# Four-layer graph network with edge gathers, attention and scatter-add aggregation

A Trainium2 kernel in raw Bass, and a series of changes to it. Each change is traced through the code, then its result is given.

The kernel runs four message-passing layers over edge groups of 640 edges and, after each layer, a node stage over chunks of 512 columns. The sync engine loads edge indices and attributes into four ring slots, and the GPSIMD engine gathers source rows and, in layer 3, scatter-adds into `back`. The tensor engine builds edge terms and window sums in PSUM; the scalar and vector engines evacuate them, form messages, normalise, and add the sums into `S`. Ring slots are handed on through per-slot semaphores such as `idx_loaded`, `gathered` and `slot_free`, while `retired` and `index_ready` order the reuse of `comb` and `back_idx`. A flag computed at the start selects a narrow or a wide form of every engine's program.

## The inputs

The reference program's inputs, by name, type and shape:

~~~text
x: float32 [12500, 32]
src: int32 [400000]
dst: int32 [400000]
edge_attr_16: float32 [400000, 16]
edge_attr_3: float32 [400000, 3]
edge_attr_32: float32 [400000, 32]
edge_attr_4: float32 [400000, 4]
edge_attr_5: float32 [400000, 5]
edge_weight1: float32 [400000, 1]
L0_gnn_W1: float32 [32, 64]
L0_gnn_b1: float32 [64]
L0_gnn_W2: float32 [64, 256]
L0_gnn_b2: float32 [256]
L0_gnn_si_w0: float32 [8, 8]
L0_gnn_si_w1: float32 [8, 8]
L1_gnn_W: float32 [6, 8, 8]
L2_gnn_w1_W: float32 [32, 32]
L2_gnn_w1_b: float32 [32]
L2_gnn_w2_W: float32 [32, 32]
L2_gnn_w2_b: float32 [32]
L2_gnn_a: float32 [1, 32]
L3_gnn_W1f: float32 [80, 64]
L3_gnn_b1f: float32 [64]
L3_gnn_W2f: float32 [64, 32]
L3_gnn_b2f: float32 [32]
L3_gnn_W1b: float32 [80, 64]
L3_gnn_b1b: float32 [64]
L3_gnn_W2b: float32 [64, 32]
L3_gnn_b2b: float32 [32]
L3_gnn_W1n: float32 [64, 64]
L3_gnn_b1n: float32 [64]
L3_gnn_W2n: float32 [64, 32]
L3_gnn_b2n: float32 [32]
~~~

## The kernel

This version passes the check below. Parts that the changes do not touch are left out, as marked.

~~~python
import math
from contextlib import ExitStack
import concourse.bass as bass
from concourse import mybir
F32 = mybir.dt.float32
I32 = mybir.dt.int32
ALU = mybir.AluOpType
ACT = mybir.ActivationFunctionType
AX = mybir.AxisListType
P = 128
T = 5
E = P * T
HALF = E // 2
W = 64
RING = 4
CH = 512
NB = CH // P
BIG = 1.0e30
EPS = 1e-5
LAYERS = 4
class Turn:
    def __init__(self, i, c, groups):
# ... lines 23 to 26 left out
    def near(self, d):
        return Turn(self.i, self.c + d, self.groups)
    def ring(self, layer):
        n = layer * self.groups + self.c
        slot = n % RING
        earlier = (layer * self.groups - slot + RING - 1) // RING
        return slot, self.i + n // RING, self.i + n // RING - earlier
def graph_kernel(nc, a, out):
    N = a["x"].shape[0]
    G = a["src"].shape[0] // E
    C = a["xT"].shape[1] // CH
    NT = C * CH
    NW = -(-N // W)
    NW += NW % 2
    DUMP = NT
    assert NW * W <= NT and G * E == a["src"].shape[0]
    ctx = ExitStack()
    with ctx:
        def sb(name, shape, dt=F32):
            return ctx.enter_context(nc.sbuf_tensor(name, shape, dt))
        def sem(name):
            return ctx.enter_context(nc.semaphore(name))
        def sems(name, n=RING):
            return [sem(f"{name}{i}") for i in range(n)]
        def dram(name, shape, dt=F32):
            return nc.dram_tensor(name, shape, dt, kind="Internal").ap()
        rows = [a["x"], dram("rows1", [NT, 32]), dram("rows2", [NT, 34]), dram("rows3", [NT, 32])]
        WIDTH = [32, 32, 34, 32]
# ... lines 55 to 59 left out
        S = sb("S", [P, NT])
        AREA = max(NT, 12 * E + 64)
        arena = sb("arena", [P, AREA])
        M = arena[0:33, 0:NT]
# ... lines 64 to 113 left out
        GP = 125 if G % 125 == 0 else 1
        GA = G // GP
        span_in = pen[:, :].bitcast(I32)
        gmin = sb("gmin", [P, 3, GA])
        chunk = sb("chunk", [97, CH])
        yc = sb("yc", [P, NB, 32])
        sq = sb("sq", [P, NB, 32])
        stat = sb("stat", [P, 6, NB])
        xn = sb("xn", [P, NB, 34])
        hs = sb("hs", [P, NB, 33])
        xTs = sb("xTs", [96, CH])
        proj_sb = sb("proj_sb", [P, NB * P])
        flow = sb("flow", [64, CH])
        nh = sb("nh", [65, CH])
        back_in = sb("back_in", [P, T, NB, 32])
        x3 = sb("x3", [P, NB, 32])
        ident = sb("ident", [P, P])
# ... lines 131 to 141 left out
        wall = sb("wall", [48, 8])
        mix = sb("mix", [P, 2, 32])
        att = sb("att", [32, 33])
        a_col = sb("a_col", [32, 1])
        nu = sb("nu", [P, 33])
        lin2 = sb("lin2", [97, 32])
        proj = sb("proj", [96, P])
        rest3 = sb("rest3", [48, P])
        b13 = sb("b13", [P, 1])
        w23 = sb("w23", [P, 64])
        b23 = sb("b23", [1, 64])
        ones = sb("ones", [1, P])
        zrow = sb("zrow", [1, HALF])
        w1n = sb("w1n", [64, 64])
        b1n = sb("b1n", [64, 1])
        w2n = sb("w2n", [65, 32])
        eps = sb("eps", [P, 1])
        zeros = sb("zeros", [64, CH])
        ps = ctx.enter_context(nc.psum_tensor("ps", [P, 8 * 512], F32))
        def bank(b, n=512):
            return ps[:, b * 512:b * 512 + n]
        const_in = sem("const_in")
        const_ready = sem("const_ready")
        weights_mm = sem("weights_mm")
# ... lines 166 to 179 left out
        weighed, msg3_ready = sem("weighed"), sem("msg3_ready")
        agg_mm = sems("agg_mm", LAYERS)
        added = sems("added", LAYERS)
        hid_mm, hid_act = sem("hid_mm"), sem("hid_act")
        w_mm, prods = sem("w_mm"), sem("prods")
        agg_out, mix_mm = sem("agg_out"), sem("mix_mm")
        waits_passed = sem("waits_passed")
        logit_mm, max_ready, bcast_mm = sem("logit_mm"), sem("max_ready"), sem("bcast_mm")
        expo_ready, exp_done = sem("expo_ready"), sem("exp_done")
        diff_ready, scale_done = sem("diff_ready"), sem("scale_done")
        srcT_mm, srcT_out = sem("srcT_mm"), sem("srcT_out")
        onehotT_ready, win_mm, pre_mm, pre_act = sem("onehotT_ready"), sem("win_mm"), sem("pre_mm"), sem("pre_act")
        lin_mm, same_ready, comb_mm = sem("lin_mm"), sem("same_ready"), sem("comb_mm")
        index_ready, retired = sem("index_ready"), sem("retired")
        scattered = sems("scattered", T)
        chunk_copied, y_mm, centered, var_ready = sem("chunk_copied"), sem("y_mm"), sem("centered"), sem("var_ready")
        std_ready, xn_ready, table_written = sem("std_ready"), sem("xn_ready"), sem("table_written")
        xt_mm, xt_copied = sem("xt_mm"), sem("xt_copied")
        logit_written, proj_mm, proj_out, proj_written = sem("logit_written"), sem("proj_mm"), sem("proj_out"), sem("proj_written")
        tr_mm, hs_ready, hs_mm, hs_out = sem("tr_mm"), sem("hs_ready"), sem("hs_mm"), sem("hs_out")
        back_in_ld, back_mm, flow_ready, nh_mm, nh_ready = sem("back_in_ld"), sem("back_mm"), sem("flow_ready"), sem("nh_mm"), sem("nh_ready")
        x3_used = sem("x3_used")
        out_written = sem("out_written")
        def groups(eng, lo, hi, body):
            n = (hi - lo) // RING
            if n:
                with eng.Fori(0, n) as i:
                    for c in range(lo, lo + RING):
                        body(Turn(i, c, G))
            for g in range(lo + n * RING, hi):
                body(Turn(0, g, G))
        def windows(eng, turn, body):
            with eng.Fori(0, NW) as w:
                body(turn.g * NW + w, w * W)
        def chunks(eng, stage, body, hi=C):
            with eng.Fori(0, hi) as c:
                body(c, c + stage * C)
        def standing(eng):
            eng.sem_inc(waits_passed, 1)
        def wait_used(eng, turn, layer):
            slot, lap, _ = turn.ring(layer)
            eng.wait_ge(slot_free[slot], lap + 1)
        def steps(wide):
            return G * NW if wide else G
        block = ctx.enter_context(nc.Block())
# ... lines 225 to 227 left out
        def per_edge(name, g):
            return a[name].rearrange("(g p t) c -> g p (t c)", p=P, t=T)[bass.ds(g, 1), :, :].rearrange("o p f -> (o p) f")
        def table_rows(table, c, width):
            return table[bass.ds(c * CH, CH), 0:width].rearrange("(b p) f -> p b f", p=P)
        CONSTS = []
        def sp_program(sp, wide):
            def index_load(turn, layer):
                slot, lap, _ = turn.ring(layer)
                sp.wait_ge(gathered[slot], lap * (16 * T))
                if layer == 3:
                    sp.wait_ge(slot_free[slot], lap)
                sp.dma_start(idx[:, slot, :], src_g[bass.ds(turn.g, 1), :, :].rearrange("o p t -> (o p) t"))\
                  .then_inc(idx_loaded[slot], 16)
                sp.wait_ge(slot_free[slot], lap)
                return slot
            def layer0(turn):
                slot = index_load(turn, 0)
                sp.dma_start(featT[0:32, slot, :], a["featT"][:, bass.ds(turn.g * E, E)]).then_inc(attrs[0][slot], 16)
                sp.dma_start(sh[:, slot, 0:T * 4], per_edge("edge_attr_4", turn.g)).then_inc(attrs[0][slot], 16)
            def layer1(turn):
# ... lines 248 to 251 left out
            def window_rows(dst, table, node, done):
                sp.dma_start(dst, table[bass.ds(node, W), :]).then_inc(done, 16)
            def layer2(turn):
                slot = index_load(turn, 2)
                sp.dma_start(dst_row[:, slot, :], dst_tp[bass.ds(turn.g, 1), :].to_broadcast([W, E])).then_inc(attrs[2][slot], 16)
                if not wide:
                    base = sp.value_load(base_i[0:1, bass.ds(turn.g, 1)], min_val=0, max_val=N - 1)
# ... lines 259 to 264 left out
            def layer3(turn):
                slot = index_load(turn, 3)
                sp.dma_start(dst_row[:, slot, :], dst_tp[bass.ds(turn.g, 1), :].to_broadcast([W, E])).then_inc(attrs[3][slot], 16)
                sp.dma_start(src_row[:, slot, :], src_tp[bass.ds(turn.g, 1), :].to_broadcast([P, E])).then_inc(attrs[3][slot], 16)
                sp.dma_start(stack[32:48, slot, :], a["attrT"][:, bass.ds(turn.g * E, E)]).then_inc(attrs[3][slot], 16)
                if not wide:
                    base = sp.value_load(base_i[0:1, bass.ds(turn.g, 1)], min_val=0, max_val=N - 1)
# ... lines 272 to 278 left out
                def body(c, n):
                    sp.wait_ge(xn_ready, n + 1)
                    sp.dma_start(table_rows(rows[stage + 1], c, WIDTH[stage + 1]), xn[:, :, 0:WIDTH[stage + 1]])\
                      .then_inc(table_written, 16)
                    if stage == 1:
                        sp.dma_start(target_logit[bass.ds(c * CH, CH), :].rearrange("(b p) o -> p (b o)", p=P), stat[:, 5, :],
                                     allow_slow_non_contiguous=True)\
                          .then_inc(logit_written, 16)
                    if stage == 2:
                        sp.wait_ge(proj_out, c + 1)
                        sp.dma_start(projected[bass.ds(c * CH, CH), :].rearrange("(b p) f -> p b f", p=P),
                                     proj_sb[:, :].rearrange("p (b f) -> p b f", b=NB)).then_inc(proj_written, 16)
# ... lines 291 to 309 left out
            def store_out(c, size):
# ... lines 311 to 315 left out
                if size % P:
                    left = size % P
                    sp.dma_start(out[bass.ds(c * CH + full * P, left), :], xn[0:left, full, 0:32]).then_inc(out_written, 16)
            whole = N // CH
            if whole:
# ... lines 321 to 331 left out
        def _(sp):
            def c(dst, src, slow=False):
                CONSTS.append(1)
                sp.dma_start(dst, src, allow_slow_non_contiguous=slow).then_inc(const_in, 16)
# ... lines 336 to 357 left out
            c(wall[:, :], a["L1_gnn_W"].rearrange("c i o -> (c i) o"))
            c(att[:, 0:32], a["L2_gnn_w2_W"])
            c(att[:, 32:33], a["L2_gnn_w2_b"].rearrange("a o -> o a"))
            c(a_col[:, :], a["L2_gnn_a"].rearrange("a o -> o a"))
            c(lin2[64:96, :], a["w1_WT"])
            c(lin2[96:97, :], a["L2_gnn_w1_b"])
            c(lin2[0:32, :], a["w2_WT"])
            c(lin2[32:33, :], a["L2_gnn_w2_b"])
            c(proj[64:96, 0:64], a["L3_gnn_W1f"][0:32, :])
            c(proj[64:96, 64:128], a["L3_gnn_W1b"][32:64, :])
            c(rest3[0:32, 0:64], a["L3_gnn_W1f"][32:64, :])
            c(rest3[0:32, 64:128], a["L3_gnn_W1b"][0:32, :])
            c(rest3[32:48, 0:64], a["L3_gnn_W1f"][64:80, :])
            c(rest3[32:48, 64:128], a["L3_gnn_W1b"][64:80, :])
# ... lines 372 to 400 left out
            with sp.If(is_wide == 0):
                sp_program(sp, False)
            with sp.Else():
                sp_program(sp, True)
        def pool_program(pool, wide):
            def gather(layer):
                def body(turn):
                    slot, lap, _ = turn.ring(layer)
                    pool.wait_ge(idx_loaded[slot], lap * 16 + 16)
                    pool.wait_ge(slot_free[slot], lap)
                    standing(pool)
                    w = WIDTH[layer]
                    for t in range(T):
                        pool.indirect_dma_start(xs[:, slot, t * w:(t + 1) * w], None, rows[layer][:, :],
                                                bass.IndirectOffsetOnAxis(ap=idx[:, slot, t:t + 1], axis=0))\
                            .then_inc(gathered[slot], 16)
                return body
            def scatter(turn):
                for t in range(T):
                    pool.wait_ge(scattered[t], turn.g * 16)
                pool.wait_ge(index_ready, turn.g + 1)
                wait_used(pool, turn, 3)
                pool.sem_inc(retired, 1)
                slot = turn.ring(3)[0]
                for t in range(T):
                    pool.indirect_dma_start(back[t][:, :], bass.IndirectOffsetOnAxis(ap=back_idx[:, slot, t:t + 1], axis=0),
                                            comb[:, slot, t * 32:(t + 1) * 32], None, compute_op=ALU.add)\
                        .then_inc(scattered[t], 16)
            for layer in range(3):
                if layer:
                    pool.wait_ge(table_written, 16 * C * layer)
                groups(pool, 0, G, gather(layer))
            pool.wait_ge(table_written, 16 * C * 3)
            pool.wait_ge(back_zero, 16 * T)
            pool.sem_inc(retired, RING - 2)
            lead = 2
# ... lines 437 to 444 left out
        @block.gpsimd
        def _(pool):
            pool.memset(S[:, :], 0.0).then_inc(zeroed, 1)
            pool.wait_ge(flag_ready, 1)
            is_wide = pool.value_load(narrow_i[0:1, 0:1], min_val=0, max_val=1)
            with pool.If(is_wide == 0):
                pool_program(pool, False)
            with pool.Else():
                pool_program(pool, True)
        def pe_program(pe, wide):
# ... lines 455 to 457 left out
            def hidden0(turn):
# ... lines 459 to 461 left out
                for h in range(2):
                    pe.matmul(hid_ps[h][0:64, :], w1[:, :], featT[0:32, slot, h * HALF:(h + 1) * HALF],
                              start=True, stop=True).then_inc(hid_mm, 1)
            def weights0(turn, first=False):
                for j, tiles in enumerate(((0, 1), (2, 3), (4,))):
                    pe.wait_ge(hid_act, turn.g * 2 + (1 if j == 0 else 2))
# ... lines 468 to 485 left out
                def body(turn):
                    hidden0(turn.near(1))
                    weights0(turn)
                    p = turn.near(-1)
                    agg0(p, p.g, p.c % 2, p.c % 2)
# ... lines 491 to 495 left out
            else:
                def body(turn, first=False):
                    hidden0(turn)
                    weights0(turn, first)
                    windows(pe, turn, lambda s, node: agg0(turn, s, turn.c % 2, 0))
# ... lines 501 to 511 left out
                def body(c, n):
                    pe.wait_ge(chunk_copied, n + 1)
                    pe.wait_ge(centered, n)
                    for b in range(NB):
                        last = pe.matmul(y_ps[:, b * 32:(b + 1) * 32], chunk[0:96, b * P:(b + 1) * P], weights[:, :],
                                         start=True, stop=True)
                    last.then_inc(y_mm, 1)
                    to_features(n)
# ... lines 520 to 531 left out
            def mix1(s):
                pe.wait_ge(agg_out, s + 1)
                pe.wait_ge(added[1], s)
                pe.matmul(mix_ps, mix[:, 0, :], agg_sb[:, 0:W], start=True, stop=False)
                pe.matmul(mix_ps, mix[0:120, 1, :], agg_sb[0:120, W:2 * W], start=False, stop=True).then_inc(mix_mm, 1)
            if not wide:
                agg1(Turn(0, 0, G), 0, 0, 0)
                def body(turn):
                    mix1(turn.near(-1).g)
                    agg1(turn, turn.g, turn.c % 2, turn.c % 2)
# ... lines 542 to 544 left out
                def body(turn):
                    def window(s, node):
                        agg1(turn, s, turn.c % 2, 0)
                        mix1(s)
                    windows(pe, turn, window)
# ... lines 550 to 555 left out
            def logits(turn, s, mslot):
                slot, lap, _ = turn.ring(2)
                pe.wait_ge(gathered[slot], lap * (16 * T) + 16 * T)
                pe.wait_ge(max_ready, s)
                for t in range(T):
# ... lines 561 to 574 left out
            def body(turn):
                if not wide:
                    logits(turn, turn.g, 0)
                    spread_max(turn.g, turn.c % 2)
                    attend(turn.g)
                else:
                    def window(s, node):
                        logits(turn, s, 0)
                        spread_max(s, 0)
                        attend(s)
                    windows(pe, turn, window)
            groups(pe, 0, G, body)
            def attention_nodes(c, n):
# ... lines 588 to 593 left out
                pe.wait_ge(hs_ready, c + 1)
                pe.wait_ge(hs_out, c)
                for b in range(NB):
                    last = pe.matmul(bank(1)[0:33, b * P:(b + 1) * P], hs[:, b, :], ident[:, :], start=True, stop=True)
                last.then_inc(hs_mm, 1)
                pe.wait_ge(hs_out, c + 1)
                pe.wait_ge(centered, n)
                for b in range(NB):
                    last = pe.matmul(y_ps[:, b * 32:(b + 1) * 32], chunk[0:97, b * P:(b + 1) * P], lin2[:, :],
                                     start=True, stop=True)
                last.then_inc(y_mm, 1)
                to_features(n)
                pe.wait_ge(xt_copied, n + 1)
                pe.wait_ge(proj_out, c)
                for b in range(NB):
                    last = pe.matmul(bank(2)[:, b * P:(b + 1) * P], xTs[64:96, b * P:(b + 1) * P], proj[64:96, :],
# ... lines 610 to 617 left out
            def srcT(turn):
                slot, lap, _ = turn.ring(3)
                pe.wait_ge(gathered[slot], lap * (16 * T) + 16 * T)
                pe.wait_ge(srcT_out, turn.g)
                for t in range(T):
# ... lines 623 to 625 left out
            def pre(turn):
# ... lines 627 to 633 left out
                for h in range(2):
                    cols = slice(h * HALF, (h + 1) * HALF)
                    pe.matmul(pre_ps[h], rest3[:, :], stack[0:48, slot, cols], start=True, stop=False)
                    if not wide:
                        pe.matmul(pre_ps[h], awin[:, slot, :], pen[:, cols], start=False, stop=True).then_inc(pre_mm, 1)
                if wide:
                    def window(s, node):
# ... lines 641 to 646 left out
                    for h in range(2):
                        pe.matmul(pre_ps[h], ones[:, :], zrow[:, :], start=False, stop=True).then_inc(pre_mm, 1)
            def second(turn):
                pe.wait_ge(pre_act, turn.g * 2 + 2)
# ... lines 651 to 655 left out
            def fwd_agg(turn, s):
                pe.wait_ge(onehot_ready[3], s + 1)
                pe.wait_ge(added[3], s)
                for t in range(T):
                    last = pe.matmul(fwd_ps, msg3[:, t, 0:32], onehot[:, 0, t, :], start=(t == 0), stop=(t == T - 1))
                last.then_inc(agg_mm[3], 1)
            def combine(turn):
                pe.wait_ge(msg3_ready, turn.g + 1)
                wait_used(pe, turn.near(-1), 3)
                standing(pe)
                if not wide:
                    fwd_agg(turn, turn.g)
                else:
                    windows(pe, turn, lambda s, node: fwd_agg(turn, s))
                pe.wait_ge(same_ready, turn.g + 1)
                for t in range(T):
                    last = pe.matmul(comb_ps[:, t * 32:(t + 1) * 32], same[:, t, :], msg3[:, t, 32:64], start=True, stop=True)
                last.then_inc(comb_mm, 1)
            t0 = Turn(0, 0, G)
            srcT(t0)
            def body(turn):
                pre(turn)
                srcT(turn.near(1))
                second(turn)
                combine(turn)
# ... lines 681 to 685 left out
            def flow_nodes(c, n):
# ... lines 687 to 689 left out
                    for t in range(T):
                        last = pe.matmul(bank(0)[32:64, b * P:(b + 1) * P], back_in[:, t, b, :], ident[:, :],
                                         start=(t == 0), stop=(t == T - 1))
                last.then_inc(back_mm, 1)
                pe.wait_ge(flow_ready, c + 1)
                pe.wait_ge(nh_ready, c)
                standing(pe)
                pe.matmul(bank(1)[0:64, :], w1n[:, :], flow[:, :], start=True, stop=True).then_inc(nh_mm, 1)
                pe.wait_ge(nh_ready, c + 1)
                pe.wait_ge(centered, n)
                for b in range(NB):
                    last = pe.matmul(y_ps[:, b * 32:(b + 1) * 32], nh[:, b * P:(b + 1) * P], w2n[:, :], start=True, stop=True)
                last.then_inc(y_mm, 1)
            chunks(pe, 3, flow_nodes)
        @block.tensor
        def _(pe):
            pe.wait_ge(const_in, 16 * len(CONSTS))
            pe.wait_ge(const_ready, 2)
            for k in range(4):
                last = pe.matmul(bank(0)[:, k * 8:k * 8 + 8], wsel_r[:, k, :], wall[:, :], start=True, stop=True)
            pe.matmul(bank(1)[:, 0:33], a_col[:, 0:1].to_broadcast([32, P]), att[:, :], start=True, stop=True)\
              .then_inc(weights_mm, 1)
            pe.wait_ge(const_ready, 3)
            pe.wait_ge(flag_ready, 1)
            is_wide = pe.value_load(narrow_i[0:1, 0:1], min_val=0, max_val=1)
            with pe.If(is_wide == 0):
                pe_program(pe, False)
            with pe.Else():
                pe_program(pe, True)
        def act_program(act, wide):
# ... lines 720 to 725 left out
            def copy_chunk(c, n, top):
                act.wait_ge(y_mm, n)
                act.activation(chunk[0:top, :], S[0:top, bass.ds(c * CH, CH)], ACT.Copy).then_inc(chunk_copied, 1)
            def std(n):
                act.wait_ge(var_ready, n + 1)
                act.activation(stat[:, 2, :], stat[:, 1, :], ACT.Sqrt, bias=eps[:, :], scale=1.0 / 32).then_inc(std_ready, 1)
            def features(c, n, extra=False):
                act.wait_ge(xt_mm, n + 1)
                if extra:
                    act.wait_ge(proj_mm, c)
                    act.activation(xTs[64:96, :], bank(7)[64:96, :], ACT.Copy)
                act.activation(S[64:96, bass.ds(c * CH, CH)], bank(7)[64:96, :], ACT.Copy).then_inc(xt_copied, 1)
            def simple(layer):
                def body(c, n):
                    copy_chunk(c, n, 96)
                    std(n)
                    features(c, n)
                act.wait_ge(added[layer], steps(wide))
                chunks(act, layer, body)
            act.wait_ge(xT_in, 16)
            simple(0)
            def out1(s):
                act.wait_ge(agg_mm[1], s + 1)
                act.wait_ge(mix_mm, s)
                act.activation(agg_sb[:, 0:W], bank(0)[:, 0:W], ACT.Copy)
                act.activation(agg_sb[0:120, W:2 * W], bank(1)[0:120, 0:W], ACT.Copy).then_inc(agg_out, 1)
            def body(turn):
                if not wide:
                    out1(turn.g)
                else:
                    windows(act, turn, lambda s, node: out1(s))
# ... lines 757 to 767 left out
                def body(turn):
                    exp_scales(turn.near(-1).g)
                    exp_edges(turn.g)
# ... lines 771 to 773 left out
                def body(turn):
                    def window(s, node):
                        exp_edges(s)
                        exp_scales(s)
                    windows(act, turn, window)
                groups(act, 0, G, body)
            def attention_nodes(c, n):
                copy_chunk(c, n, 96)
                act.wait_ge(hs_mm, c + 1)
                act.activation(chunk[0:33, :], bank(1)[0:33, :], ACT.Copy).then_inc(hs_out, 1)
                std(n)
                features(c, n, True)
                act.wait_ge(proj_mm, c + 1)
                act.wait_ge(proj_written, c * 16)
                act.activation(proj_sb[:, :], bank(2), ACT.Copy).then_inc(proj_out, 1)
            act.wait_ge(added[2], steps(wide))
            chunks(act, 2, attention_nodes)
            def srcT(turn):
                slot, lap, _ = turn.ring(3)
                act.wait_ge(srcT_mm, turn.g + 1)
                act.wait_ge(slot_free[slot], lap)
                act.activation(stack[0:32, slot, :], ps[0:32, 0:E], ACT.Copy).then_inc(srcT_out, 1)
            def relu3(turn):
                act.wait_ge(lin_mm, turn.g)
# ... lines 798 to 801 left out
            def relu_out(turn):
                act.wait_ge(lin_mm, turn.g + 1)
                act.wait_ge(comb_mm, turn.g)
                act.activation(msg3[:, :, :], bank(4)[:, 0:T * 64], ACT.Relu).then_inc(msg3_ready, 1)
            def comb_out(turn):
                act.wait_ge(comb_mm, turn.g + 1)
                act.wait_ge(index_ready, turn.g + 1)
                act.wait_ge(retired, turn.g)
                slot = turn.ring(3)[0]
                act.activation(comb[:, slot, :], bank(5)[:, 0:T * 32], ACT.Copy).then_inc(slot_free[slot], 1)
            srcT(Turn(0, 0, G))
            def body(turn):
                relu3(turn)
                srcT(turn.near(1))
                relu_out(turn)
                comb_out(turn)
# ... lines 818 to 822 left out
            def flow_nodes(c, n):
                act.wait_ge(back_mm, c + 1)
                act.wait_ge(nh_mm, c)
                act.activation(flow[0:32, :], S[0:32, bass.ds(c * CH, CH)], ACT.Copy)
                act.activation(flow[32:64, :], bank(0)[32:64, :], ACT.Copy).then_inc(flow_ready, 1)
                act.wait_ge(nh_mm, c + 1)
                act.wait_ge(y_mm, n)
# ... lines 830 to 834 left out
        def _(act):
            act.wait_ge(const_in, 16 * len(CONSTS))
            act.wait_ge(const_ready, 3)
            act.wait_ge(flag_ready, 1)
            is_wide = act.value_load(narrow_i[0:1, 0:1], min_val=0, max_val=1)
            with act.If(is_wide == 0):
                act_program(act, False)
            with act.Else():
                act_program(act, True)
        def dve_program(v, wide):
# ... lines 845 to 849 left out
            def base_of(g):
                return v.value_load(base_i[0:1, bass.ds(g, 1)], min_val=0, max_val=N - 1)
            def add(layer, s, node, rows_, psum, done=None):
                v.wait_ge(agg_mm[layer] if done is None else done, s + 1)
                win = S[0:rows_, bass.ds(node, W)]
                v.tensor_tensor(win, psum, win, ALU.add).then_inc(added[layer], 1)
                v.drain()
            def wide_start(turn):
# ... lines 858 to 866 left out
            def products0(turn, first=False):
                slot, lap, local = turn.ring(0)
                v.wait_ge(gathered[slot], lap * (16 * T) + 16 * T)
                v.wait_ge(attrs[0][slot], local * 32 + 32)
                x = xs[:, slot, 0:T * 32].rearrange("p (t f) -> p t f", t=T)
# ... lines 872 to 886 left out
                                    x[:, lo:hi, 0:8].unsqueeze(3).to_broadcast([P, n, 8, 8]), ALU.mult)
                    v.tensor_tensor(pC[:, lo:hi, :, :, :],
                                    w_ps[:, lo:hi, 192:256].rearrange("p t (i o) -> p t i o", o=8).unsqueeze(2)
                                    .to_broadcast([P, n, 3, 8, 8]),
                                    vs[:, lo:hi, :, :].unsqueeze(4).to_broadcast([P, n, 3, 8, 8]), ALU.mult)\
                     .then_inc(prods, 1)
                v.drain()
                if wide:
                    v.wait_ge(agg_mm[0], turn.g * NW)
                elif not first:
                    v.wait_ge(agg_mm[0], turn.g - 1)
                msg = msg0[:, turn.c % 2, :, :]
                v.tensor_reduce(msg[:, :, 0:8], pA[:, :, :, :].rearrange("p t i o -> p t o i"), AX.X, ALU.add)
                v.tensor_reduce(mB[:, :, :], pB[:, :, :, :].rearrange("p t i o -> p t o i"), AX.X, ALU.add)
                v.tensor_reduce(msg[:, :, 32:56].rearrange("p t (m o) -> p t m o", m=3),
                                pC[:, :, :, :, :].rearrange("p t m i o -> p t m o i"), AX.X, ALU.add)
                v.drain()
                last = v.tensor_tensor(msg[:, :, 8:32].rearrange("p t (o m) -> p t o m", m=3),
                                       mB[:, :, :].unsqueeze(3).to_broadcast([P, T, 8, 3]),
                                       h[:, :, 1:4].unsqueeze(2).to_broadcast([P, T, 8, 3]), ALU.mult)
                last.then_inc(slot_free[slot], 1)
            agg0_ps = bank(5)[0:56, 0:W]
            def narrow_onehot(layer, turn, first=False):
                if not first:
                    v.wait_ge(agg_mm[layer], turn.g - 1)
                one_hot(turn.c % 2, rel_of(turn)).then_inc(onehot_ready[layer], 1)
            if not wide:
                t0 = Turn(0, 0, G)
                narrow_onehot(0, t0, True)
                products0(t0, True)
                def body(turn):
                    narrow_onehot(0, turn)
                    products0(turn)
                    p = turn.near(-1).g
                    add(0, p, base_of(p), 56, agg0_ps)
                groups(v, 1, G, body)
                add(0, G - 1, base_of(G - 1), 56, agg0_ps)
            else:
                def body(turn):
                    products0(turn)
                    wide_start(turn)
                    def window(s, node):
                        one_hot(0, wrel[:, :]).then_inc(onehot_ready[0], 1)
                        add(0, s, node, 56, agg0_ps)
                        wide_next()
                    windows(v, turn, window)
                groups(v, 0, G, body)
            y_ps = bank(6)[:, 0:NB * 32].rearrange("p (b f) -> p b f", b=NB)
            def clear(c, n):
                v.wait_ge(chunk_copied, n + 1)
                v.tensor_scalar(S[0:64, bass.ds(c * CH, CH)], zeros[:, :], 0.0, None, ALU.add)
            def layer_norm(n, y):
                v.tensor_reduce(stat[:, 0, :], y, AX.X, ALU.add)
                v.drain()
                v.tensor_scalar(stat[:, 3, :], stat[:, 0, :], -1.0 / 32, None, ALU.mult)
                v.drain()
                v.tensor_tensor(yc[:, :, :], y, stat[:, 3, :].unsqueeze(2).to_broadcast([P, NB, 32]), ALU.add).then_inc(centered, 1)
                v.drain()
                v.tensor_tensor(sq[:, :, :], yc[:, :, :], yc[:, :, :], ALU.mult)
                v.drain()
                v.tensor_reduce(stat[:, 1, :], sq[:, :, :], AX.X, ALU.add).then_inc(var_ready, 1)
                v.wait_ge(std_ready, n + 1)
                v.reciprocal(stat[:, 4, :], stat[:, 2, :])
                v.drain()
# ... lines 951 to 962 left out
            chunks(v, 0, plain_nodes)
            def products1(turn, first=False):
                slot, lap, local = turn.ring(1)
                v.wait_ge(gathered[slot], lap * (16 * T) + 16 * T)
                v.wait_ge(attrs[1][slot], local * 48 + 48)
                if wide:
# ... lines 969 to 977 left out
                last = v.tensor_tensor(pr[:, :, 128:248].rearrange("p t (k f) -> p t k f", k=5),
                                       x[:, :, 8:32].unsqueeze(2).to_broadcast([P, T, 5, 24]),
                                       sh[:, slot, 4 * T:9 * T].rearrange("p (t k) -> p t k", t=T).unsqueeze(3)
                                       .to_broadcast([P, T, 5, 24]), ALU.mult)
                last.then_inc(slot_free[slot], 1)
            mix_ps = bank(2)[0:32, 0:W]
            if not wide:
                narrow_onehot(1, Turn(0, 0, G), True)
                products1(Turn(0, 0, G), True)
                def body(turn):
                    narrow_onehot(1, turn)
                    products1(turn)
                    p = turn.near(-1).g
                    add(1, p, base_of(p), 32, mix_ps, mix_mm)
# ... lines 992 to 994 left out
                def body(turn):
                    products1(turn)
                    wide_start(turn)
                    def window(s, node):
                        one_hot(0, wrel[:, :]).then_inc(onehot_ready[1], 1)
                        add(1, s, node, 32, mix_ps, mix_mm)
                        wide_next()
                    windows(v, turn, window)
# ... lines 1003 to 1024 left out
            def local_max(turn, s, node_col, qslot, qcount, frees=None):
                slot, lap, local = turn.ring(2)
                v.wait_ge(attrs[2][slot], local * 16 + 16)
                v.tensor_scalar(pen[:, :], dst_row[:, slot, :], node_col, -BIG, ALU.not_equal, ALU.mult)
                waited = v.drain()
                if frees is not None:
                    waited.then_inc(slot_free[frees.ring(2)[0]], 1)
                v.wait_ge(logit_mm, s + 1)
                standing(v)
                v.tensor_tensor_reduce(out=junk[0:W, :], in0=pen[:, :], in1=logit_ps, scale=1.0, scalar=-BIG, op0=ALU.add,
                                       op1=ALU.max, accum_out=mcol[:, 0:1])
                v.drain()
                v.wait_ge(win_loaded[0][qslot], qcount)
                v.wait_ge(bcast_mm, s)
                v.tensor_tensor(mcol[:, 1:2], mcol[:, 0:1], qwin[:, qslot:qslot + 1], ALU.add)
                v.drain()
                v.tensor_tensor(mcol[:, 2:3], qwin[:, qslot:qslot + 1], mcol[:, 1:2], ALU.subtract).then_inc(max_ready, 1)
            def exponents(turn, s):
# ... lines 1043 to 1053 left out
                else:
                    v.tensor_tensor(expo[:, 2, :].unsqueeze(2), expo[:, 0, :].unsqueeze(2), x[:, :, 33:34], ALU.add)
                    v.drain()
                    v.tensor_scalar(expo[:, 1, :], expo[:, 2, :], 1.0, None, ALU.min).then_inc(expo_ready, 1)
            def weigh(turn, s):
                slot, _, _ = turn.ring(2)
# ... lines 1060 to 1081 left out
            if not wide:
                def front(turn, frees=None):
                    slot, _, local = turn.ring(2)
                    local_max(turn, turn.g, node_of[:, bass.ds(turn.g, 1)], slot, local * 16 + 16, frees)
# ... lines 1086 to 1092 left out
                def body(turn):
                    p = turn.near(-1)
                    front(turn, p)
                    node = base_of(p.g)
                    merge_max(p.g, p.c % 2, node)
                    exponents(turn, turn.g)
                    merge_sums(p.g, node)
                    weigh(turn, turn.g)
                groups(v, 1, G, body)
                v.drain().then_inc(slot_free[Turn(0, G - 1, G).ring(2)[0]], 1)
                node = base_of(G - 1)
                merge_max(G - 1, (G - 1) % 2, node)
                merge_sums(G - 1, node)
            else:
                def body(turn):
                    wide_start(turn)
                    def window(s, node):
                        local_max(turn, s, wnode[:, :], 0, s * 16 + 16)
                        one_hot(0, wrel[:, :]).then_inc(onehot_ready[2], 1)
                        v.drain()
                        exponents(turn, s)
                        weigh(turn, s)
                        merge_max(s, 0, node)
                        merge_sums(s, node)
                        wide_next()
                    windows(v, turn, window)
                    v.drain().then_inc(slot_free[turn.ring(2)[0]], 1)
                groups(v, 0, G, body)
            def attention_nodes(c, n):
# ... lines 1122 to 1137 left out
            def target_onehot(turn, s, node_col):
# ... lines 1139 to 1142 left out
                else:
                    v.wait_ge(pre_mm, s * 2)
                v.tensor_scalar(pen[:, :], dst_row[:, slot, :], node_col, None, ALU.is_equal).then_inc(onehotT_ready, 1)
            def same_source(turn):
                slot, lap, _ = turn.ring(3)
                v.wait_ge(comb_mm, turn.g)
                v.wait_ge(idx_loaded[slot], lap * 16 + 16)
                v.tensor_tensor(same[:, :, :], src_row[:, slot, :].rearrange("p (t e) -> p t e", t=T),
                                idx[:, slot, :].unsqueeze(2).to_broadcast([P, T, P]), ALU.is_equal).then_inc(same_ready, 1)
# ... lines 1152 to 1158 left out
                v.drain()
                v.wait_ge(retired, turn.g)
                v.tensor_tensor(back_idx[:, slot, :], back_tmp[:, 2, :], idx[:, slot, :], ALU.add).then_inc(index_ready, 1)
            fwd_ps = bank(6)[0:32, 0:W]
            def onehot3(turn):
# ... lines 1164 to 1172 left out
                def body(turn):
                    front3(turn)
                    p = turn.near(-1).g
                    add(3, p, base_of(p), 32, fwd_ps)
# ... lines 1177 to 1194 left out
            def flow_nodes(c, n):
                v.wait_ge(y_mm, n + 1)
                v.wait_ge(back_in_ld, c * (16 * (T + 1)) + 16 * (T + 1))
                v.scalar_tensor_tensor(sq[:, :, :], y_ps, 0.0, x3[:, :, :], ALU.max, ALU.add).then_inc(x3_used, 1)
                v.drain()
                layer_norm(n, sq[:, :, :])
# ... lines 1201 to 1210 left out
            for c in range(whole, C):
                finish(c, stored)
                size = N - c * CH
                stored += (size >= P) + (size % P > 0)
        @block.vector
        def _(v):
            for t, x in ((chunk[96:97, :], 1.0), (nh[64:65, :], 1.0), (si[:, :], 0.0), (w23[:, :], 0.0), (lin2[:, :], 0.0), (ones[:, :], 1.0),
                         (zrow[:, :], 0.0), (eps[:, :], EPS), (zeros[:, :], 0.0), (hidT[64:65, :, :], 1.0)):
                v.memset(t, x)
            v.drain().then_inc(const_ready, 1)
            v.memset(xn[:, :, 32:33], 1.0)
            v.memset(xs[:, :, :], 0.0)
            v.drain().then_inc(const_ready, 1)
            v.wait_ge(const_in, 16 * len(CONSTS))
            v.tensor_scalar(w2[:, 64:128], w2[:, 64:128], 1.0 / math.sqrt(3.0), None, ALU.mult)
            v.scalar_tensor_tensor(fold0[64:96, :], si[64:96, :], 1.0 / math.sqrt(8.0), fold0[64:96, :], ALU.mult, ALU.add)
            v.tensor_tensor(lin2[64:96, :], lin2[64:96, :], fold1[64:96, :], ALU.add)
            v.wait_ge(weights_mm, 1)
            for k in range(2):
                v.tensor_scalar(mix[:, k, 0:8], bank(0)[:, 16 * k:16 * k + 8], wsel_c[:, k, 0:1], None, ALU.mult)
                for m in range(3):
                    v.tensor_scalar(mix[:, k, 8 + m:32:3], bank(0)[:, 16 * k + 8:16 * k + 16], wsel_c[:, k, 1 + m:2 + m],
                                    None, ALU.mult)
            v.tensor_scalar(nu[:, 0:32], bank(1)[:, 0:32], -1.0, None, ALU.mult)
            v.tensor_copy(nu[:, 32:33], bank(1)[:, 32:33])
            v.drain().then_inc(const_ready, 1)
            for k in range(GA):
                v.wait_ge(prep_in, 16 * (k + 2))
                view = span_in[0:GP, :] if GP <= W else junk[0:GP, :].bitcast(I32)
                v.tensor_reduce(gmin[0:GP, 0, k:k + 1], view, AX.X, ALU.min)
                v.tensor_reduce(gmin[0:GP, 1, k:k + 1], view, AX.X, ALU.max)
                v.drain().then_inc(prep_min, 1)
            v.tensor_tensor(gmin[0:GP, 2, :], gmin[0:GP, 1, :], gmin[0:GP, 0, :], ALU.subtract)
            v.drain().then_inc(prep_min, 1)
            v.wait_ge(prep_back, 32)
            v.tensor_reduce(stat[0:1, 0, 0:1], junk[0:1, 0:G], AX.X, ALU.max)
            v.tensor_copy(base_i[:, :], base_f[0:1, :])
            v.tensor_scalar(node_of[:, :], base_f[0:W, :], pcol[0:W, 0:1], None, ALU.add)
            v.drain()
            v.tensor_scalar(narrow_i[:, :], stat[0:1, 0, 0:1], float(W) - 0.5, None, ALU.is_gt)
            v.drain().then_inc(flag_ready, 1)
            is_wide = v.value_load(narrow_i[0:1, 0:1], min_val=0, max_val=1)
            with v.If(is_wide == 0):
                v.tensor_tensor(rel[:, :].rearrange("p (g t) -> p g t", t=T), dst_all[:, :].rearrange("p (g t) -> p g t", t=T),
                                base_f[:, :].unsqueeze(2).to_broadcast([P, G, T]), ALU.subtract)
                v.drain()
                dve_program(v, False)
            with v.Else():
                v.tensor_copy(rel[:, :], dst_all[:, :])
                v.drain()
                dve_program(v, True)
# ... lines 1262 to 1294 left out
def _constants():
    import numpy as np
    f32 = np.float32
    c = {"c_ident": np.eye(P, dtype=f32), "c_iota": np.tile(np.arange(W, dtype=f32), (P, 1))}
# ... lines 1299 to 1331 left out
def kernel(**inputs):
# ... lines 1333 to 1364 left out
    a = {k: nc.dram_tensor(f"in_{k}", v.shape, mybir.dt.from_np(v.dtype), kind="ExternalInput").ap()
         for k, v in arrays.items()}
    out = nc.dram_tensor("out_x", [n, 32], F32, kind="ExternalOutput").ap()
# ... lines 1368 to 1371 left out
~~~

## The check

Each version is built for the chip and then run in the instruction-level simulator with its race detector on. The run must end, and the outputs must be finite and agree with the reference within bounds. A version can fail by a data race (a PSUM bank conflict among them), a semaphore race, a deadlock, NaN or inf, wrong values, a read of memory that it has not written, or a refusal by the build. The simulator fills memory that was never written with NaN and refuses most reads of bytes that still belong to an earlier tile.

## Change 1, to the kernel above

This one passes the check and is taken as given; some later changes start from it.

~~~diff
--- before.py
+++ after.py
@@ -693,7 +693,6 @@
                 last.then_inc(back_mm, 1)
                 pe.wait_ge(flow_ready, c + 1)
                 pe.wait_ge(nh_ready, c)
-                standing(pe)
                 pe.matmul(bank(1)[0:64, :], w1n[:, :], flow[:, :], start=True, stop=True).then_inc(nh_mm, 1)
                 pe.wait_ge(nh_ready, c + 1)
                 pe.wait_ge(centered, n)
@@ -805,7 +804,6 @@
                 act.activation(msg3[:, :, :], bank(4)[:, 0:T * 64], ACT.Relu).then_inc(msg3_ready, 1)
             def comb_out(turn):
                 act.wait_ge(comb_mm, turn.g + 1)
-                act.wait_ge(index_ready, turn.g + 1)
                 act.wait_ge(retired, turn.g)
                 slot = turn.ring(3)[0]
                 act.activation(comb[:, slot, :], bank(5)[:, 0:T * 32], ACT.Copy).then_inc(slot_free[slot], 1)
~~~

## Change 2, on top of change 1

~~~diff
--- before.py
+++ after.py
@@ -156,7 +156,6 @@
         b1n = sb("b1n", [64, 1])
         w2n = sb("w2n", [65, 32])
         eps = sb("eps", [P, 1])
-        zeros = sb("zeros", [64, CH])
         ps = ctx.enter_context(nc.psum_tensor("ps", [P, 8 * 512], F32))
         def bank(b, n=512):
             return ps[:, b * 512:b * 512 + n]
@@ -183,7 +182,7 @@
         hid_mm, hid_act = sem("hid_mm"), sem("hid_act")
         w_mm, prods = sem("w_mm"), sem("prods")
         agg_out, mix_mm = sem("agg_out"), sem("mix_mm")
-        waits_passed = sem("waits_passed")
+        m_init = sem("m_init")
         logit_mm, max_ready, bcast_mm = sem("logit_mm"), sem("max_ready"), sem("bcast_mm")
         expo_ready, exp_done = sem("expo_ready"), sem("exp_done")
         diff_ready, scale_done = sem("diff_ready"), sem("scale_done")
@@ -195,6 +194,7 @@
         chunk_copied, y_mm, centered, var_ready = sem("chunk_copied"), sem("y_mm"), sem("centered"), sem("var_ready")
         std_ready, xn_ready, table_written = sem("std_ready"), sem("xn_ready"), sem("table_written")
         xt_mm, xt_copied = sem("xt_mm"), sem("xt_copied")
+        cleared = sem("cleared")
         logit_written, proj_mm, proj_out, proj_written = sem("logit_written"), sem("proj_mm"), sem("proj_out"), sem("proj_written")
         tr_mm, hs_ready, hs_mm, hs_out = sem("tr_mm"), sem("hs_ready"), sem("hs_mm"), sem("hs_out")
         back_in_ld, back_mm, flow_ready, nh_mm, nh_ready = sem("back_in_ld"), sem("back_mm"), sem("flow_ready"), sem("nh_mm"), sem("nh_ready")
@@ -214,8 +214,6 @@
         def chunks(eng, stage, body, hi=C):
             with eng.Fori(0, hi) as c:
                 body(c, c + stage * C)
-        def standing(eng):
-            eng.sem_inc(waits_passed, 1)
         def wait_used(eng, turn, layer):
             slot, lap, _ = turn.ring(layer)
             eng.wait_ge(slot_free[slot], lap + 1)
@@ -234,8 +232,6 @@
             def index_load(turn, layer):
                 slot, lap, _ = turn.ring(layer)
                 sp.wait_ge(gathered[slot], lap * (16 * T))
-                if layer == 3:
-                    sp.wait_ge(slot_free[slot], lap)
                 sp.dma_start(idx[:, slot, :], src_g[bass.ds(turn.g, 1), :, :].rearrange("o p t -> (o p) t"))\
                   .then_inc(idx_loaded[slot], 16)
                 sp.wait_ge(slot_free[slot], lap)
@@ -408,7 +404,6 @@
                     slot, lap, _ = turn.ring(layer)
                     pool.wait_ge(idx_loaded[slot], lap * 16 + 16)
                     pool.wait_ge(slot_free[slot], lap)
-                    standing(pool)
                     w = WIDTH[layer]
                     for t in range(T):
                         pool.indirect_dma_start(xs[:, slot, t * w:(t + 1) * w], None, rows[layer][:, :],
@@ -418,9 +413,9 @@
             def scatter(turn):
                 for t in range(T):
                     pool.wait_ge(scattered[t], turn.g * 16)
+                pool.sem_inc(retired, 1)
                 pool.wait_ge(index_ready, turn.g + 1)
                 wait_used(pool, turn, 3)
-                pool.sem_inc(retired, 1)
                 slot = turn.ring(3)[0]
                 for t in range(T):
                     pool.indirect_dma_start(back[t][:, :], bass.IndirectOffsetOnAxis(ap=back_idx[:, slot, t:t + 1], axis=0),
@@ -662,7 +657,6 @@
             def combine(turn):
                 pe.wait_ge(msg3_ready, turn.g + 1)
                 wait_used(pe, turn.near(-1), 3)
-                standing(pe)
                 if not wide:
                     fwd_agg(turn, turn.g)
                 else:
@@ -888,12 +882,12 @@
                                     .to_broadcast([P, n, 3, 8, 8]),
                                     vs[:, lo:hi, :, :].unsqueeze(4).to_broadcast([P, n, 3, 8, 8]), ALU.mult)\
                      .then_inc(prods, 1)
-                v.drain()
                 if wide:
                     v.wait_ge(agg_mm[0], turn.g * NW)
                 elif not first:
                     v.wait_ge(agg_mm[0], turn.g - 1)
                 msg = msg0[:, turn.c % 2, :, :]
+                v.drain()
                 v.tensor_reduce(msg[:, :, 0:8], pA[:, :, :, :].rearrange("p t i o -> p t o i"), AX.X, ALU.add)
                 v.tensor_reduce(mB[:, :, :], pB[:, :, :, :].rearrange("p t i o -> p t o i"), AX.X, ALU.add)
                 v.tensor_reduce(msg[:, :, 32:56].rearrange("p t (m o) -> p t m o", m=3),
@@ -932,7 +926,7 @@
             y_ps = bank(6)[:, 0:NB * 32].rearrange("p (b f) -> p b f", b=NB)
             def clear(c, n):
                 v.wait_ge(chunk_copied, n + 1)
-                v.tensor_scalar(S[0:64, bass.ds(c * CH, CH)], zeros[:, :], 0.0, None, ALU.add)
+                v.memset(S[0:64, bass.ds(c * CH, CH)], 0.0).then_inc(cleared, 1)
             def layer_norm(n, y):
                 v.tensor_reduce(stat[:, 0, :], y, AX.X, ALU.add)
                 v.drain()
@@ -1028,7 +1022,6 @@
                 if frees is not None:
                     waited.then_inc(slot_free[frees.ring(2)[0]], 1)
                 v.wait_ge(logit_mm, s + 1)
-                standing(v)
                 v.tensor_tensor_reduce(out=junk[0:W, :], in0=pen[:, :], in1=logit_ps, scale=1.0, scalar=-BIG, op0=ALU.add,
                                        op1=ALU.max, accum_out=mcol[:, 0:1])
                 v.drain()
@@ -1213,7 +1206,7 @@
         @block.vector
         def _(v):
             for t, x in ((chunk[96:97, :], 1.0), (nh[64:65, :], 1.0), (si[:, :], 0.0), (w23[:, :], 0.0), (lin2[:, :], 0.0), (ones[:, :], 1.0),
-                         (zrow[:, :], 0.0), (eps[:, :], EPS), (zeros[:, :], 0.0), (hidT[64:65, :, :], 1.0)):
+                         (zrow[:, :], 0.0), (eps[:, :], EPS), (hidT[64:65, :, :], 1.0)):
                 v.memset(t, x)
             v.drain().then_inc(const_ready, 1)
             v.memset(xn[:, :, 32:33], 1.0)
~~~

The change drops `zeros`, `standing` and the layer-3 `slot_free` wait before the `idx` load, clears `S` by memset, increments `retired` earlier in `scatter`, and moves a drain. Two things are to be checked: whether every layer-3 read of `idx[:, slot, :]` finishes before `index_load` overwrites it, and whether each `retired` count implies that the scatter which last read that slot of `comb` and `back_idx` has finished.

In layer 3 the vector engine reads `idx[:, slot, :]` in the compare that raises `same_ready` and again in the add that writes `back_idx` and raises `index_ready`. Turn 4 takes turn 0's slot, since `slot = n % RING`. Before its load one wait is left, `sp.wait_ge(gathered[slot], lap * (16 * T))`, 80 per lap. Turn 0's five gathers complete that count, and `gather` has them wait for `idx_loaded[slot]` and for `slot_free[slot]` at turn 0's own lap, which counts earlier uses. The wait that includes turn 0's `comb_out` now stands after the load. So the gathers can land and the load overwrite the slot while turn 0's add has yet to read it.

`retired` starts at `RING - 2`, or 2, and scatter k raises it to k + 3 once every `scattered[t]` has reached k * 16. Hence `retired` at g means that scatter g - 4, the last on that slot, has landed. That place holds; the write of `idx` against the `back_idx` read is unordered.

Verdict: it fails with a data race.

Result: the version failed with a data race.

~~~text
RaceCondition: Single-core race (core 0)
WRITE(idx) without proper synchronization with prior op READ(idx) which is DVE instruction #26431, but this WRITE is only synchronized with DVE instructions through #26416. The current op is SDMA packets on HWDGE queue of SP (qSPDynamicHW) engines 0,1,2,3,4,5,6,7,8,9,10,11,12,13,14,15 (#6457 on engine 0).
Prior Instruction I-6838 : DVE TensorTensor wait:S[retired]>=0 out=[dt.int32@back_idx_set+15:[[20, 128], [1, 5]]] in=[dt.float32@back_tmp_set+10:[[15, 128], [1, 5]], dt.int32@idx_set+15:[[20, 128], [1, 5]]] op=AluOpType.add  update:S[index_ready]++1
[cut]
~~~

## Change 3, on top of change 1

This one passes the check and is taken as given; later changes start from it.

~~~diff
--- before.py
+++ after.py
@@ -156,7 +156,6 @@
         b1n = sb("b1n", [64, 1])
         w2n = sb("w2n", [65, 32])
         eps = sb("eps", [P, 1])
-        zeros = sb("zeros", [64, CH])
         ps = ctx.enter_context(nc.psum_tensor("ps", [P, 8 * 512], F32))
         def bank(b, n=512):
             return ps[:, b * 512:b * 512 + n]
@@ -183,7 +182,7 @@
         hid_mm, hid_act = sem("hid_mm"), sem("hid_act")
         w_mm, prods = sem("w_mm"), sem("prods")
         agg_out, mix_mm = sem("agg_out"), sem("mix_mm")
-        waits_passed = sem("waits_passed")
+        m_init = sem("m_init")
         logit_mm, max_ready, bcast_mm = sem("logit_mm"), sem("max_ready"), sem("bcast_mm")
         expo_ready, exp_done = sem("expo_ready"), sem("exp_done")
         diff_ready, scale_done = sem("diff_ready"), sem("scale_done")
@@ -195,6 +194,7 @@
         chunk_copied, y_mm, centered, var_ready = sem("chunk_copied"), sem("y_mm"), sem("centered"), sem("var_ready")
         std_ready, xn_ready, table_written = sem("std_ready"), sem("xn_ready"), sem("table_written")
         xt_mm, xt_copied = sem("xt_mm"), sem("xt_copied")
+        cleared = sem("cleared")
         logit_written, proj_mm, proj_out, proj_written = sem("logit_written"), sem("proj_mm"), sem("proj_out"), sem("proj_written")
         tr_mm, hs_ready, hs_mm, hs_out = sem("tr_mm"), sem("hs_ready"), sem("hs_mm"), sem("hs_out")
         back_in_ld, back_mm, flow_ready, nh_mm, nh_ready = sem("back_in_ld"), sem("back_mm"), sem("flow_ready"), sem("nh_mm"), sem("nh_ready")
@@ -214,8 +214,6 @@
         def chunks(eng, stage, body, hi=C):
             with eng.Fori(0, hi) as c:
                 body(c, c + stage * C)
-        def standing(eng):
-            eng.sem_inc(waits_passed, 1)
         def wait_used(eng, turn, layer):
             slot, lap, _ = turn.ring(layer)
             eng.wait_ge(slot_free[slot], lap + 1)
@@ -408,7 +406,6 @@
                     slot, lap, _ = turn.ring(layer)
                     pool.wait_ge(idx_loaded[slot], lap * 16 + 16)
                     pool.wait_ge(slot_free[slot], lap)
-                    standing(pool)
                     w = WIDTH[layer]
                     for t in range(T):
                         pool.indirect_dma_start(xs[:, slot, t * w:(t + 1) * w], None, rows[layer][:, :],
@@ -418,9 +415,9 @@
             def scatter(turn):
                 for t in range(T):
                     pool.wait_ge(scattered[t], turn.g * 16)
+                pool.sem_inc(retired, 1)
                 pool.wait_ge(index_ready, turn.g + 1)
                 wait_used(pool, turn, 3)
-                pool.sem_inc(retired, 1)
                 slot = turn.ring(3)[0]
                 for t in range(T):
                     pool.indirect_dma_start(back[t][:, :], bass.IndirectOffsetOnAxis(ap=back_idx[:, slot, t:t + 1], axis=0),
@@ -662,7 +659,6 @@
             def combine(turn):
                 pe.wait_ge(msg3_ready, turn.g + 1)
                 wait_used(pe, turn.near(-1), 3)
-                standing(pe)
                 if not wide:
                     fwd_agg(turn, turn.g)
                 else:
@@ -888,12 +884,12 @@
                                     .to_broadcast([P, n, 3, 8, 8]),
                                     vs[:, lo:hi, :, :].unsqueeze(4).to_broadcast([P, n, 3, 8, 8]), ALU.mult)\
                      .then_inc(prods, 1)
-                v.drain()
                 if wide:
                     v.wait_ge(agg_mm[0], turn.g * NW)
                 elif not first:
                     v.wait_ge(agg_mm[0], turn.g - 1)
                 msg = msg0[:, turn.c % 2, :, :]
+                v.drain()
                 v.tensor_reduce(msg[:, :, 0:8], pA[:, :, :, :].rearrange("p t i o -> p t o i"), AX.X, ALU.add)
                 v.tensor_reduce(mB[:, :, :], pB[:, :, :, :].rearrange("p t i o -> p t o i"), AX.X, ALU.add)
                 v.tensor_reduce(msg[:, :, 32:56].rearrange("p t (m o) -> p t m o", m=3),
@@ -932,7 +928,7 @@
             y_ps = bank(6)[:, 0:NB * 32].rearrange("p (b f) -> p b f", b=NB)
             def clear(c, n):
                 v.wait_ge(chunk_copied, n + 1)
-                v.tensor_scalar(S[0:64, bass.ds(c * CH, CH)], zeros[:, :], 0.0, None, ALU.add)
+                v.memset(S[0:64, bass.ds(c * CH, CH)], 0.0).then_inc(cleared, 1)
             def layer_norm(n, y):
                 v.tensor_reduce(stat[:, 0, :], y, AX.X, ALU.add)
                 v.drain()
@@ -1028,7 +1024,6 @@
                 if frees is not None:
                     waited.then_inc(slot_free[frees.ring(2)[0]], 1)
                 v.wait_ge(logit_mm, s + 1)
-                standing(v)
                 v.tensor_tensor_reduce(out=junk[0:W, :], in0=pen[:, :], in1=logit_ps, scale=1.0, scalar=-BIG, op0=ALU.add,
                                        op1=ALU.max, accum_out=mcol[:, 0:1])
                 v.drain()
@@ -1213,7 +1208,7 @@
         @block.vector
         def _(v):
             for t, x in ((chunk[96:97, :], 1.0), (nh[64:65, :], 1.0), (si[:, :], 0.0), (w23[:, :], 0.0), (lin2[:, :], 0.0), (ones[:, :], 1.0),
-                         (zrow[:, :], 0.0), (eps[:, :], EPS), (zeros[:, :], 0.0), (hidT[64:65, :, :], 1.0)):
+                         (zrow[:, :], 0.0), (eps[:, :], EPS), (hidT[64:65, :, :], 1.0)):
                 v.memset(t, x)
             v.drain().then_inc(const_ready, 1)
             v.memset(xn[:, :, 32:33], 1.0)
~~~

## Change 4, on top of change 3

~~~diff
--- before.py
+++ after.py
@@ -121,6 +121,7 @@
         stat = sb("stat", [P, 6, NB])
         xn = sb("xn", [P, NB, 34])
         hs = sb("hs", [P, NB, 33])
+        hT2 = sb("hT2", [33, CH])
         xTs = sb("xTs", [96, CH])
         proj_sb = sb("proj_sb", [P, NB * P])
         flow = sb("flow", [64, CH])
@@ -145,6 +146,7 @@
         a_col = sb("a_col", [32, 1])
         nu = sb("nu", [P, 33])
         lin2 = sb("lin2", [97, 32])
+        out2 = sb("out2", [33, 32])
         proj = sb("proj", [96, P])
         rest3 = sb("rest3", [48, P])
         b13 = sb("b13", [P, 1])
@@ -232,8 +234,6 @@
             def index_load(turn, layer):
                 slot, lap, _ = turn.ring(layer)
                 sp.wait_ge(gathered[slot], lap * (16 * T))
-                if layer == 3:
-                    sp.wait_ge(slot_free[slot], lap)
                 sp.dma_start(idx[:, slot, :], src_g[bass.ds(turn.g, 1), :, :].rearrange("o p t -> (o p) t"))\
                   .then_inc(idx_loaded[slot], 16)
                 sp.wait_ge(slot_free[slot], lap)
@@ -359,8 +359,8 @@
             c(a_col[:, :], a["L2_gnn_a"].rearrange("a o -> o a"))
             c(lin2[64:96, :], a["w1_WT"])
             c(lin2[96:97, :], a["L2_gnn_w1_b"])
-            c(lin2[0:32, :], a["w2_WT"])
-            c(lin2[32:33, :], a["L2_gnn_w2_b"])
+            c(out2[0:32, :], a["w2_WT"])
+            c(out2[32:33, :], a["L2_gnn_w2_b"])
             c(proj[64:96, 0:64], a["L3_gnn_W1f"][0:32, :])
             c(proj[64:96, 64:128], a["L3_gnn_W1b"][32:64, :])
             c(rest3[0:32, 0:64], a["L3_gnn_W1f"][32:64, :])
@@ -596,8 +596,9 @@
                 pe.wait_ge(hs_out, c + 1)
                 pe.wait_ge(centered, n)
                 for b in range(NB):
-                    last = pe.matmul(y_ps[:, b * 32:(b + 1) * 32], chunk[0:97, b * P:(b + 1) * P], lin2[:, :],
-                                     start=True, stop=True)
+                    pe.matmul(y_ps[:, b * 32:(b + 1) * 32], hT2[:, b * P:(b + 1) * P], out2[:, :], start=True, stop=False)
+                    last = pe.matmul(y_ps[:, b * 32:(b + 1) * 32], chunk[64:97, b * P:(b + 1) * P], lin2[64:97, :],
+                                     start=False, stop=True)
                 last.then_inc(y_mm, 1)
                 to_features(n)
                 pe.wait_ge(xt_copied, n + 1)
@@ -775,7 +776,7 @@
             def attention_nodes(c, n):
                 copy_chunk(c, n, 96)
                 act.wait_ge(hs_mm, c + 1)
-                act.activation(chunk[0:33, :], bank(1)[0:33, :], ACT.Copy).then_inc(hs_out, 1)
+                act.activation(hT2[:, :], bank(1)[0:33, :], ACT.Copy).then_inc(hs_out, 1)
                 std(n)
                 features(c, n, True)
                 act.wait_ge(proj_mm, c + 1)
@@ -800,6 +801,7 @@
                 act.activation(msg3[:, :, :], bank(4)[:, 0:T * 64], ACT.Relu).then_inc(msg3_ready, 1)
             def comb_out(turn):
                 act.wait_ge(comb_mm, turn.g + 1)
+                act.wait_ge(index_ready, turn.g + 1)
                 act.wait_ge(retired, turn.g)
                 slot = turn.ring(3)[0]
                 act.activation(comb[:, slot, :], bank(5)[:, 0:T * 32], ACT.Copy).then_inc(slot_free[slot], 1)
~~~

The change splits the attention matmul into two accumulating matmuls over new buffers `hT2` and `out2`, drops the layer-3 `slot_free` wait before the `idx` load, and restores the `index_ready` wait in `comb_out`. Two things are to be checked: whether layer-3 reads of `idx[:, slot, :]` finish before `index_load` overwrites it, and whether the matmul pair into `y_ps` sums the same terms as the single matmul.

The load into `idx[:, slot, :]` keeps only `sp.wait_ge(gathered[slot], lap * (16 * T))` before it. That count says the slot's gathers are done, not the vector engine's `back_idx` add; the restored `index_ready` wait delays `slot_free`, which sync now checks after the load. The first reload, turn 4 of layer 3, is thus unordered. It needs layer 3's turn-0 gathers, which follow `pool.wait_ge(table_written, 16 * C * 3)`, so all attention chunks come earlier.

In those chunks the terms add up: rows 0 to 32 come from `hT2` and `out2`, rows 64 to 96 from `chunk` and `lin2`, and the dropped rows 33 to 63 of `lin2` were zero. But 33 rows exceed a 32-row tile, so the two matmuls occupy 64-row tiles starting at partitions 0 and 64. Both write the same 32 fp32 columns of bank 6 on 128 partitions, with no wait between. The Trainium skill's page "PSUM — Partial Sum Buffer" states that different row tiles may not write one bank and quadrant together and that software must order them; at four or more columns they raise a collision. The pair collides in the first chunk.

Verdict: it fails with a data race.

Result: the version failed with a data race.

~~~text
PsumBankConflict: PSUM bank conflict (core 0): PE WRITE(ps) and the earlier PE WRITE(ps) both use PSUM bank 6, partitions 0-31, and nothing orders them: the earlier instruction is PE instruction #22914 and engine PE is only synchronized with PE instructions through #22913. PSUM collision: two Tensor Engine matmuls from different row tiles (stationary operands at SBUF partitions 0 and 64, tiling mode 64x128) write the same PSUM bank quadrant (partitions 0-127 and 0-127) without ordering. The PE array runs different row tiles of one tiling mode concurrently; on trn2 this is NRT error 1004 (PSUM_COLLISION) at 4 or more fp32 columns per matmul and silently wrong sums at 1-2 columns. Order the two with a semaphore wait, or put them on different banks. (neuron-cc's scheduler fences such pairs, in a pass concourse does not run; Tile serializes the accesses to each PSUM bank.)
[cut]
~~~

## Change 5, on top of change 3

~~~diff
--- before.py
+++ after.py
@@ -182,7 +182,7 @@
         hid_mm, hid_act = sem("hid_mm"), sem("hid_act")
         w_mm, prods = sem("w_mm"), sem("prods")
         agg_out, mix_mm = sem("agg_out"), sem("mix_mm")
-        m_init = sem("m_init")
+        waits_passed = sem("waits_passed")
         logit_mm, max_ready, bcast_mm = sem("logit_mm"), sem("max_ready"), sem("bcast_mm")
         expo_ready, exp_done = sem("expo_ready"), sem("exp_done")
         diff_ready, scale_done = sem("diff_ready"), sem("scale_done")
@@ -800,6 +800,7 @@
                 act.activation(msg3[:, :, :], bank(4)[:, 0:T * 64], ACT.Relu).then_inc(msg3_ready, 1)
             def comb_out(turn):
                 act.wait_ge(comb_mm, turn.g + 1)
+                act.wait_ge(index_ready, turn.g + 1)
                 act.wait_ge(retired, turn.g)
                 slot = turn.ring(3)[0]
                 act.activation(comb[:, slot, :], bank(5)[:, 0:T * 32], ACT.Copy).then_inc(slot_free[slot], 1)
~~~

The change replaces the semaphore `m_init` with one named `waits_passed`, and adds a wait on `index_ready` to `comb_out` before its wait on `retired`. Two things are to be checked: whether `slot_free[slot]` now implies that the `back_idx` computation has finished reading `idx[:, slot, :]`, and whether the waits on `index_ready`, `retired` and `slot_free` among `comb_out`, `scatter` and the vector engine form no cycle.

The add that writes `back_idx[:, slot, :]` reads `idx[:, slot, :]` and itself carries `.then_inc(index_ready, 1)`, so `index_ready` at g + 1 means that turn g's read is over. `comb_out` now waits for that count before the activation that raises `slot_free[slot]`. In layer 3 `index_load` waits for `slot_free[slot]` at `lap` ahead of its load, so turn g + 4 reloads the slot after that read. The renamed declaration still allocates one semaphore.

For the circle, `comb_out` of turn g needs `index_ready` at g + 1, and the add behind it needs `retired` at g. `retired` starts at 2, and scatter k raises it to k + 3 right after `scattered[t]` reached k * 16. Turns 0 to 2 pass on the starting 2; otherwise k is g - 3, which needs scatters 0 to g - 4 to have landed. Scatter g - 4 needs `index_ready` at g - 3 and `slot_free` from `comb_out` of turn g - 4. These steps go back four turns at a time until they reach the starting count, so they do not close. The kernel above has the same `index_ready` wait in `comb_out`, raises `retired` later, and still ends.

Verdict: it passes the check.

Result: the version passed the check.
